# DLRM tower: seven one-hot tables in every block, table staging moved into buffers not yet in use, four equal MLP groups, and a reordered interleave of work

A Trainium2 kernel in raw Bass, reviewed for correctness before it was run.

## The reference

~~~python
import numpy as np
import jax
import jax.numpy as jnp
def _softmax(x, axis=-1):
    return jax.nn.softmax(x, axis=axis)
def _gelu(x):
    return jax.nn.gelu(x, approximate=True)
def _silu(x):
    return jax.nn.silu(x)
def _sigmoid(x):
    return jax.nn.sigmoid(x)
def _layernorm(x, axis=-1, eps=1e-05):
    m = jnp.mean(x, axis=axis, keepdims=True)
    v = jnp.var(x, axis=axis, keepdims=True)
    return (x - m) / jnp.sqrt(v + eps)
def _scatter_add(tgt, idx, src, axis=0):
    return tgt.at[idx].add(src)
def _segment_sum(src, seg, n):
    return jax.ops.segment_sum(src, seg, n)
kernel_name = 'mk_dlrm_tower_d1_rec_r8_ca6f78'
def setup_inputs(seed: int=0):
    np.random.seed(seed)
    _w = jnp.asarray
    def _rec_inputs():
        import jax
        import jax.numpy as jnp
        _tk = jax.random.key(seed)
        ids = jnp.stack([jax.random.randint(jax.random.fold_in(_tk, 200 + f), (2048,), 0, v, jnp.int32) for f, v in enumerate([1000, 12500, 1250, 125000, 1250, 1250, 1250, 1000, 1000, 12500, 1000, 1250, 1250, 1250, 1250, 1000, 1250, 12500, 12500, 1250, 1250, 1250, 1000, 1000, 1250, 1250])], axis=1)
        tbl_0 = 0.05 * jax.random.normal(jax.random.fold_in(_tk, 500 + 0), (1000, 128), jnp.float32)
        tbl_1 = 0.05 * jax.random.normal(jax.random.fold_in(_tk, 500 + 1), (12500, 128), jnp.float32)
        tbl_2 = 0.05 * jax.random.normal(jax.random.fold_in(_tk, 500 + 2), (1250, 128), jnp.float32)
        tbl_3 = 0.05 * jax.random.normal(jax.random.fold_in(_tk, 500 + 3), (125000, 128), jnp.float32)
        tbl_4 = 0.05 * jax.random.normal(jax.random.fold_in(_tk, 500 + 4), (1250, 128), jnp.float32)
        tbl_5 = 0.05 * jax.random.normal(jax.random.fold_in(_tk, 500 + 5), (1250, 128), jnp.float32)
        tbl_6 = 0.05 * jax.random.normal(jax.random.fold_in(_tk, 500 + 6), (1250, 128), jnp.float32)
        tbl_7 = 0.05 * jax.random.normal(jax.random.fold_in(_tk, 500 + 7), (1000, 128), jnp.float32)
        tbl_8 = 0.05 * jax.random.normal(jax.random.fold_in(_tk, 500 + 8), (1000, 128), jnp.float32)
        tbl_9 = 0.05 * jax.random.normal(jax.random.fold_in(_tk, 500 + 9), (12500, 128), jnp.float32)
        tbl_10 = 0.05 * jax.random.normal(jax.random.fold_in(_tk, 500 + 10), (1000, 128), jnp.float32)
        tbl_11 = 0.05 * jax.random.normal(jax.random.fold_in(_tk, 500 + 11), (1250, 128), jnp.float32)
        tbl_12 = 0.05 * jax.random.normal(jax.random.fold_in(_tk, 500 + 12), (1250, 128), jnp.float32)
        tbl_13 = 0.05 * jax.random.normal(jax.random.fold_in(_tk, 500 + 13), (1250, 128), jnp.float32)
        tbl_14 = 0.05 * jax.random.normal(jax.random.fold_in(_tk, 500 + 14), (1250, 128), jnp.float32)
        tbl_15 = 0.05 * jax.random.normal(jax.random.fold_in(_tk, 500 + 15), (1000, 128), jnp.float32)
        tbl_16 = 0.05 * jax.random.normal(jax.random.fold_in(_tk, 500 + 16), (1250, 128), jnp.float32)
        tbl_17 = 0.05 * jax.random.normal(jax.random.fold_in(_tk, 500 + 17), (12500, 128), jnp.float32)
        tbl_18 = 0.05 * jax.random.normal(jax.random.fold_in(_tk, 500 + 18), (12500, 128), jnp.float32)
        tbl_19 = 0.05 * jax.random.normal(jax.random.fold_in(_tk, 500 + 19), (1250, 128), jnp.float32)
        tbl_20 = 0.05 * jax.random.normal(jax.random.fold_in(_tk, 500 + 20), (1250, 128), jnp.float32)
        tbl_21 = 0.05 * jax.random.normal(jax.random.fold_in(_tk, 500 + 21), (1250, 128), jnp.float32)
        tbl_22 = 0.05 * jax.random.normal(jax.random.fold_in(_tk, 500 + 22), (1000, 128), jnp.float32)
        tbl_23 = 0.05 * jax.random.normal(jax.random.fold_in(_tk, 500 + 23), (1000, 128), jnp.float32)
        tbl_24 = 0.05 * jax.random.normal(jax.random.fold_in(_tk, 500 + 24), (1250, 128), jnp.float32)
        tbl_25 = 0.05 * jax.random.normal(jax.random.fold_in(_tk, 500 + 25), (1250, 128), jnp.float32)
        _rk = jax.random.fold_in(_tk, 7)
        r_dense_features = -0.000520686 + 1.00062 * jax.random.normal(jax.random.fold_in(_rk, 101), (2048, 128), jnp.float32)
        W_top1 = 0.0405887 * jax.random.normal(jax.random.fold_in(_tk, 801), (607, 512), jnp.float32)
        W_top2 = 0.0441942 * jax.random.normal(jax.random.fold_in(_tk, 802), (512, 256), jnp.float32)
        W_top3 = 0.0625 * jax.random.normal(jax.random.fold_in(_tk, 803), (256, 1), jnp.float32)
        b_top1 = jnp.zeros((512,), jnp.float32)
        b_top2 = jnp.zeros((256,), jnp.float32)
        return (r_dense_features, ids, tbl_0, tbl_1, tbl_2, tbl_3, tbl_4, tbl_5, tbl_6, tbl_7, tbl_8, tbl_9, tbl_10, tbl_11, tbl_12, tbl_13, tbl_14, tbl_15, tbl_16, tbl_17, tbl_18, tbl_19, tbl_20, tbl_21, tbl_22, tbl_23, tbl_24, tbl_25, W_top1, b_top1, W_top2, b_top2, W_top3)
    r_dense_features, ids, tbl_0, tbl_1, tbl_2, tbl_3, tbl_4, tbl_5, tbl_6, tbl_7, tbl_8, tbl_9, tbl_10, tbl_11, tbl_12, tbl_13, tbl_14, tbl_15, tbl_16, tbl_17, tbl_18, tbl_19, tbl_20, tbl_21, tbl_22, tbl_23, tbl_24, tbl_25, W_top1, b_top1, W_top2, b_top2, W_top3 = _rec_inputs()
    def _L0_rec_setup():
        import jax, jax.numpy as jnp
        import numpy as np
        B, F, D = (2048, 26, 128)
        key = jax.random.key(seed)
        k1, k2 = jax.random.split(key)
        dense_features = jax.random.normal(k1, (B, D), dtype=jnp.float32)
        sparse_values = jax.random.normal(k2, (B, F, D), dtype=jnp.float32)
        return {'dense_features': dense_features, 'sparse_values': sparse_values}
    _L0_rec_all = _L0_rec_setup()
    _L0_rec_in = {k: v for k, v in _L0_rec_all.items() if k in ()}
    del _L0_rec_all
    return {'r_dense_features': r_dense_features, 'ids': ids, 'tbl_0': tbl_0, 'tbl_1': tbl_1, 'tbl_2': tbl_2, 'tbl_3': tbl_3, 'tbl_4': tbl_4, 'tbl_5': tbl_5, 'tbl_6': tbl_6, 'tbl_7': tbl_7, 'tbl_8': tbl_8, 'tbl_9': tbl_9, 'tbl_10': tbl_10, 'tbl_11': tbl_11, 'tbl_12': tbl_12, 'tbl_13': tbl_13, 'tbl_14': tbl_14, 'tbl_15': tbl_15, 'tbl_16': tbl_16, 'tbl_17': tbl_17, 'tbl_18': tbl_18, 'tbl_19': tbl_19, 'tbl_20': tbl_20, 'tbl_21': tbl_21, 'tbl_22': tbl_22, 'tbl_23': tbl_23, 'tbl_24': tbl_24, 'tbl_25': tbl_25, 'W_top1': W_top1, 'b_top1': b_top1, 'W_top2': W_top2, 'b_top2': b_top2, 'W_top3': W_top3}
def reference(r_dense_features, ids, tbl_0, tbl_1, tbl_2, tbl_3, tbl_4, tbl_5, tbl_6, tbl_7, tbl_8, tbl_9, tbl_10, tbl_11, tbl_12, tbl_13, tbl_14, tbl_15, tbl_16, tbl_17, tbl_18, tbl_19, tbl_20, tbl_21, tbl_22, tbl_23, tbl_24, tbl_25, W_top1, b_top1, W_top2, b_top2, W_top3):
    import jax
    import jax.numpy as jnp
    def _L0_rec_ref(dense_features, sparse_values):
        import jax, jax.numpy as jnp
        import numpy as np
        B, F, D = (2048, 26, 128)
        sd = jnp.einsum('bfd,bd->bf', sparse_values, dense_features)
        ss = jnp.einsum('bfd,bgd->bfg', sparse_values, sparse_values)
        iu, ju = jnp.triu_indices(F, k=1)
        pairs = ss[:, iu, ju]
        return jnp.concatenate([dense_features, sd, pairs], axis=1)
    e = jnp.stack([tbl_0[ids[:, 0]], tbl_1[ids[:, 1]], tbl_2[ids[:, 2]], tbl_3[ids[:, 3]], tbl_4[ids[:, 4]], tbl_5[ids[:, 5]], tbl_6[ids[:, 6]], tbl_7[ids[:, 7]], tbl_8[ids[:, 8]], tbl_9[ids[:, 9]], tbl_10[ids[:, 10]], tbl_11[ids[:, 11]], tbl_12[ids[:, 12]], tbl_13[ids[:, 13]], tbl_14[ids[:, 14]], tbl_15[ids[:, 15]], tbl_16[ids[:, 16]], tbl_17[ids[:, 17]], tbl_18[ids[:, 18]], tbl_19[ids[:, 19]], tbl_20[ids[:, 20]], tbl_21[ids[:, 21]], tbl_22[ids[:, 22]], tbl_23[ids[:, 23]], tbl_24[ids[:, 24]], tbl_25[ids[:, 25]]], axis=1)
    z = _L0_rec_ref(r_dense_features, e)
    z = z.reshape(z.shape[0], -1)
    h = jnp.concatenate([z, r_dense_features], axis=1)
    h = jnp.maximum(h @ W_top1 + b_top1, 0.0)
    h = jnp.maximum(h @ W_top2 + b_top2, 0.0)
    y = h @ W_top3
    return y
_drawn_inputs = setup_inputs
def setup_inputs(seed=0):
    import zlib
    import numpy as np
    out = dict(_drawn_inputs(seed))
    spreads = {'b_top1': (0.0, 0.1), 'b_top2': (0.0, 0.1)}
    factors = {}
    for name, (base, spread) in spreads.items():
        noise = np.random.default_rng([zlib.crc32(name.encode()), seed]).standard_normal(out[name].shape)
        drawn = base * np.exp(spread * noise) if base else spread * noise
        out[name] = jnp.asarray(drawn.astype(out[name].dtype))
    for name, factor in factors.items():
        out[name] = (out[name] * factor).astype(out[name].dtype)
    return out
~~~

## The kernel before

This version gave wrong values:

~~~text
output 0 (2048, 1): relative error 4.688e-01 (under 2e-2 is asked for); farthest at (233, 0): -0.5428476333618164 for 0.7468392848968506
~~~

~~~python
from contextlib import ExitStack
import concourse.bass as bass
from concourse import mybir
F32 = mybir.dt.float32
F32R = mybir.dt.float32r
I32 = mybir.dt.int32
ALU = mybir.AluOpType
ACT = mybir.ActivationFunctionType
P = 128
D = 128
QUAD = 32
J = P // QUAD
BANK = 512
BLOCK = 4
E_RING = 10
X_SLOTS = 2
HOT_RING = 4
GATHER_GROUP = 4
HOT_TABLES = [4, 7, 7, 5]
ONE_HOT_ROWS = 1000
ALONE = 0
GROUPS = [4, 4, 4, 2, 2]
def runs(positions):
    out = []
    for i, x in enumerate(positions):
        if out and x == out[-1][1] + out[-1][2]:
            out[-1][2] += 1
        else:
            out.append([i, x, 1])
    return out
def dlrm_kernel(nc, dense, ids, id_columns, tables, w1, b1, w2, b2, w3, out):
    B = dense.shape[0]
    TILES = B // P
    F = len(tables)
    V = F + 1
    PAIRS = V * (V - 1) // 2
    N1, N2 = w2.shape
    M1, M2 = N1 // P, N2 // P
    CH = 3
    PC = PAIRS // CH
    assert PC * CH == PAIRS and PC <= P and sum(GROUPS) == TILES and B == P * TILES
    hot = [f for f in range(F) if tables[f].shape[0] == ONE_HOT_ROWS]
    KR = 125
    KC = ONE_HOT_ROWS // KR
    NH = max(HOT_TABLES)
    BLOCKS = TILES // BLOCK
    assert len(hot) >= NH and len(HOT_TABLES) == BLOCKS
    units = [(n, i) for n in range(BLOCKS) for i in range(HOT_TABLES[n])]
    units_to = [sum(HOT_TABLES[:n]) for n in range(BLOCKS + 1)]
    UNITS = len(units)
    first_unit = [units.index(next(x for x in units if x[1] == i)) for i in range(NH)]
    members = []
    for t in range(TILES):
        arrive = [0] + [f + 1 for f in range(F) if f not in hot[:HOT_TABLES[t // BLOCK]]]
        members.append([arrive[g:g + GATHER_GROUP] for g in range(0, len(arrive), GATHER_GROUP)])
    group_at = [sum(len(m) for m in members[:t]) for t in range(TILES)]
    ring_rows = [0] * E_RING
    gathers_by = []
    for k, m in enumerate(m for tile in members for m in tile):
        ring_rows[k % E_RING] += len(m) - (0 in m)
        gathers_by.append(ring_rows[k % E_RING])
    XW = P * V
    PAD = QUAD - V
    first_pair = [g * (V - 1) - g * (g - 1) // 2 for g in range(V)]
    g_first = [sum(GROUPS[:g]) for g in range(len(GROUPS))]
    g_last = [g_first[g] + GROUPS[g] - 1 for g in range(len(GROUPS))]
    group_of = [g for g, w in enumerate(GROUPS) for _ in range(w)]
    STEPS = UNITS * KC
    def steps_before(t):
        n, k = divmod(t, BLOCK)
        here, then = units_to[min(n + 1, BLOCKS)] * KC, units_to[min(n + 2, BLOCKS)] * KC
        return here + (then - here) * k // BLOCK
    BURSTS = 4
    FILLS = [range(r, min(r + J, V - 1)) for r in range(0, V - 1, J)]
    rows_of = lambda g: [("rows", g, r) for r in FILLS]
    pairs_of = lambda g: [("pairs", g, c) for c in range(CH)]
    layer1_of = lambda g: [("layer1", g, m) for m in range(M1)]
    layer2_of = lambda g: [("layer2", g, m) for m in range(M2)]
    layer3_of = lambda g: [("layer3", g, 0)]
    after = {(t, i): [] for t in range(TILES) for i in range(BURSTS)}
    before = {t: [] for t in range(TILES + 1)}
    for g, e in enumerate(g_last):
        left = TILES - 1 - e
        if left >= 4:
            after[e + 1, 0] += rows_of(g)[:4]
            after[e + 1, 1] += rows_of(g)[4:]
            after[e + 1, 2] += pairs_of(g)[:1]
            after[e + 1, 3] += pairs_of(g)[1:]
            if left > 4:
                places = [(e + 2, 0), (e + 2, 2), (e + 3, 0), (e + 3, 2), (e + 4, 0), (e + 4, 2), (e + 5, 3)]
            else:
                places = [(e + 2, 0), (e + 2, 1), (e + 2, 2), (e + 2, 3), (e + 3, 1), (e + 3, 2), (e + 3, 3)]
            for place, part in zip(places, layer1_of(g) + layer2_of(g) + layer3_of(g)):
                after[place].append(part)
        else:
            before[e + 1] += rows_of(g) + pairs_of(g) + layer1_of(g) + layer2_of(g) + layer3_of(g)
    def mixed(picks, others):
        out = []
        for n, piece in enumerate(others):
            out += picks[len(picks) * n // len(others):len(picks) * (n + 1) // len(others)] + [piece]
        return out if others else list(picks)
    def steps_after(t, i):
        s0, s1 = steps_before(t), steps_before(t + 1)
        return min(s1, s0 - (-(s1 - s0) // BURSTS) * (i + 1))
    def between(t, i):
        picks = [("pick", t, s) for s in range(steps_after(t, i - 1), steps_after(t, i))]
        turns = [("turn", t + 1, g) for g in range(2 * i, 2 * i + 2)
                 if t + 1 < TILES - ALONE and g < len(members[t + 1])]
        return mixed(picks, turns + after[t, i])
    def at_first():
        out = []
        for s in range(steps_before(0)):
            out.append(("pick", 0, s))
            out += [("turn", 0, g) for g in range(len(members[0]))
                    if s + 1 == steps_before(0) * (4 * len(members[0]) + 6 * (g + 1)) // (10 * len(members[0]))]
        return out
    def at_start_of(t):
        return before[t] + [("turn", t, g) for g in range(len(members[t]) if TILES - ALONE <= t < TILES else 0)]
    use_at = {}
    for t in range(TILES + 1):
        for piece in before[t] + [x for i in range(BURSTS) for x in after.get((t, i), [])]:
            use_at[piece] = len(use_at)
    ctx = ExitStack()
    with ctx:
        def sb(name, shape, dt=F32):
            return ctx.enter_context(nc.sbuf_tensor(name, shape, dt))
        def sem(name):
            return ctx.enter_context(nc.semaphore(name))
        ident = sb("ident", [P, P])
        ids_sb = sb("ids_sb", [P, TILES * F], I32)
        row_of_i = sb("row_of_i", [P, KC], I32)
        row_of = sb("row_of", [P, KC])
        rows_in = sb("rows_in", [P, E_RING, GATHER_GROUP, D])
        vecs = sb("vecs", [P, X_SLOTS, XW + PAD])
        tab_hi = sb("tab_hi", [P, NH, KC, D], F32R)
        tab_lo = sb("tab_lo", [P, NH, KC, D], F32R)
        id_rows = sb("id_rows", [P, 2, BANK], I32)
        hots = sb("hots", [P, HOT_RING, BANK], F32R)
        picked = sb("picked", [P, 2, NH, BANK])
        gram = sb("gram", [P, V - 1, BLOCK, QUAD])
        pairs_row = sb("pairs_row", [P, J, PAIRS])
        pairs_col = sb("pairs_col", [P, CH, BLOCK, J, QUAD])
        dense_col = sb("dense_col", [P, 2, BLOCK, P])
        w1_dense = sb("w1_dense", [P, 2, N1])
        w1_pairs = sb("w1_pairs", [P, CH, N1])
        w2_sb = sb("w2_sb", [P, M1, N2])
        w3_sb = sb("w3_sb", [P, M2])
        b1_sb = sb("b1_sb", [P, M1])
        b2_sb = sb("b2_sb", [P, M2])
        h1 = sb("h1", [P, M1, BANK])
        h2 = sb("h2", [P, M2, BANK])
        y_sb = sb("y_sb", [P, TILES])
        stage = [h1[:, 2 * s:2 * s + 2, :].rearrange("p a n -> p (a n)")[0:KR, 0:KC * D] for s in range(2)]
        turn_ps = ctx.enter_context(nc.psum_tensor("turn_ps", [P, BANK], F32))
        gram_ps = [ctx.enter_context(nc.psum_tensor(f"gram_ps{i}", [P, BANK], F32)) for i in range(2)]
        mlp_ps = [ctx.enter_context(nc.psum_tensor(f"mlp_ps{i}", [P, BANK], F32)) for i in range(2)]
        pick_ps = [ctx.enter_context(nc.psum_tensor(f"pick_ps{i}", [P, BANK], F32)) for i in range(2)]
        ids_ps = ctx.enter_context(nc.psum_tensor("ids_ps", [P, BANK], F32))
        ids_landed = sem("ids_landed")
        landed = [sem(f"landed{s}") for s in range(E_RING)]
        dense_landed = [sem(f"dense_landed{s}") for s in range(2)]
        table_landed = [sem(f"table_landed{s}") for s in range(2)]
        id_rows_landed = [sem(f"id_rows_landed{s}") for s in range(2)]
        weights_landed = sem("weights_landed")
        ident_ready = sem("ident_ready")
        row_of_made = sem("row_of_made")
        row_of_ready = sem("row_of_ready")
        pads_zero = sem("pads_zero")
        w1_added = sem("w1_added")
        table_hi = sem("table_hi")
        table_lo = sem("table_lo")
        turned = sem("turned")
        turn_taken = sem("turn_taken")
        vecs_ready = sem("vecs_ready")
        ids_shown = sem("ids_shown")
        hot_made = sem("hot_made")
        hot_used = sem("hot_used")
        pick_taken = sem("pick_taken")
        gram_done = sem("gram_done")
        gram_taken = sem("gram_taken")
        bank_full = [sem(f"bank_full{i}") for i in range(2)]
        bank_taken = [sem(f"bank_taken{i}") for i in range(2)]
        y_stored = sem("y_stored")
        WEIGHT_LOADS = 2 + CH + 4
        block = ctx.enter_context(nc.Block())
        def wait_taken(eng, number):
            eng.wait_ge(bank_taken[number % 2], number // 2 + 1)
        def slot_vecs(t):
            return vecs[:, t % X_SLOTS, 0:XW].rearrange("p (s v) -> p s v", v=V)
        def unit_ids(u):
            n, i = units[u]
            return id_columns[hot[i]:hot[i] + 1, n * BANK:(n + 1) * BANK].to_broadcast([P, BANK])
        def units_shown(t):
            return min(UNITS, -(-min(STEPS, steps_before(t + 1) + HOT_RING) // KC))
        @block.sync
        def _(sp):
            sp.dma_start(ids_sb[:, :], ids.rearrange("(p t) f -> p (t f)", t=TILES)).then_inc(ids_landed, 16)
            def load_dense(t):
                k = group_at[t]
                if k >= E_RING:
                    sp.wait_ge(turned, k - E_RING + 1)
                sp.dma_start(rows_in[:, k % E_RING, 0, :],
                             dense.rearrange("(p t) d -> t p d", t=TILES)[t]).then_inc(dense_landed[t % 2], 16)
            def load_ids(u):
                if u >= 2:
                    sp.wait_ge(ids_shown, u - 1)
                sp.dma_start(id_rows[:, u % 2, :], unit_ids(u)).then_inc(id_rows_landed[u % 2], 16)
            def load_table(i):
                if i >= 2:
                    sp.wait_ge(table_lo, i - 1)
                sp.dma_start(stage[i % 2], tables[hot[i]].rearrange("(p c) d -> p (c d)", c=KC)
                             ).then_inc(table_landed[i % 2], 16)
            def load_unit(u):
                for i in range(NH):
                    if first_unit[i] == u + 1:
                        load_table(i)
                load_ids(u)
            load_table(0)
            load_unit(0)
            load_unit(1)
            load_dense(0)
            load_dense(1)
            sp.dma_start(w1_dense[:, 0, :], w1[0:D, :]).then_inc(weights_landed, 16)
            sp.dma_start(w1_dense[:, 1, :], w1[D + PAIRS:2 * D + PAIRS, :]).then_inc(weights_landed, 16)
            for c in range(CH):
                sp.dma_start(w1_pairs[0:PC, c, :], w1[D + c * PC:D + (c + 1) * PC, :]).then_inc(weights_landed, 16)
            sp.dma_start(w2_sb[:, :, :], w2.rearrange("(k p) n -> p k n", p=P)).then_inc(weights_landed, 16)
            sp.dma_start(w3_sb[:, :], w3.rearrange("(k p) n -> p (k n)", p=P),
                         allow_slow_non_contiguous=True).then_inc(weights_landed, 16)
            sp.dma_start(b1_sb[:, :], b1.rearrange("(k p) -> p k", p=P),
                         allow_slow_non_contiguous=True).then_inc(weights_landed, 16)
            sp.dma_start(b2_sb[:, :], b2.rearrange("(k p) -> p k", p=P),
                         allow_slow_non_contiguous=True).then_inc(weights_landed, 16)
            for u in range(2, units_to[1]):
                load_unit(u)
            u = units_to[1]
            for t in range(TILES):
                while u < units_shown(t):
                    load_unit(u)
                    u += 1
                if t + 2 < TILES:
                    load_dense(t + 2)
            wait_taken(sp, use_at["layer3", len(GROUPS) - 1, 0])
            sp.dma_start(out.rearrange("(p t) n -> p (t n)", t=TILES), y_sb[:, :]).then_inc(y_stored, 16)
            sp.wait_ge(y_stored, 16)
        @block.gpsimd
        def _(pool):
            nc.gpsimd.memset(ident[:, :], 0.0).then_inc(row_of_made, 1)
            pool.wait_ge(row_of_made, 1)
            nc.gpsimd.affine_select(out=ident[:, :], in_=ident[:, :], compare_op=ALU.not_equal, fill=1.0, base=0,
                                    pattern=[[-1, P]], channel_multiplier=1).then_inc(ident_ready, 1)
            nc.gpsimd.iota(row_of_i[:, :], [[1, KC]], base=0, channel_multiplier=KC).then_inc(row_of_made, 1)
            pool.wait_ge(ids_landed, 16)
            for t in range(TILES):
                for g, group in enumerate(members[t]):
                    k = group_at[t] + g
                    if k >= E_RING:
                        pool.wait_ge(turned, k - E_RING + 1)
                    for i, pos in enumerate(group):
                        if pos == 0:
                            continue
                        f = pos - 1
                        nc.gpsimd.indirect_dma_start(
                            rows_in[:, k % E_RING, i, :], None, tables[f],
                            bass.IndirectOffsetOnAxis(ap=ids_sb[:, t * F + f:t * F + f + 1], axis=0),
                        ).then_inc(landed[k % E_RING], 16)
        @block.tensor
        def _(pe):
            def take_bank(number):
                if number >= 2:
                    wait_taken(pe, number - 2)
                return number % 2
            def turn(t, g):
                k = group_at[t] + g
                pe.wait_ge(landed[k % E_RING], 16 * gathers_by[k])
                if g == 0:
                    pe.wait_ge(dense_landed[t % 2], 16 * (t // 2 + 1))
                if k >= 1:
                    pe.wait_ge(turn_taken, k)
                for i in range(len(members[t][g])):
                    mm = nc.tensor.transpose(turn_ps[:, i * P:(i + 1) * P],
                                             rows_in[:, k % E_RING, i, :], ident[:, :])
                mm.then_inc(turned, 1)
            def pick(s):
                u, c = divmod(s, KC)
                i = units[u][1]
                if u == first_unit[i] and c == 0:
                    pe.wait_ge(table_lo, i + 1)
                    pe.wait_ge(table_hi, i + 1)
                if c == 0 and u >= 2:
                    pe.wait_ge(pick_taken, u - 1)
                pe.wait_ge(hot_made, s + 1)
                nc.tensor.matmul(pick_ps[u % 2][:, :], tab_hi[0:KR, i, c, :], hots[0:KR, s % HOT_RING, :],
                                 start=(c == 0), stop=False)
                nc.tensor.matmul(pick_ps[u % 2][:, :], tab_lo[0:KR, i, c, :], hots[0:KR, s % HOT_RING, :],
                                 start=False, stop=(c == KC - 1)).then_inc(hot_used, 1)
            def products(t, i):
                flat = vecs[:, t % X_SLOTS, :]
                h, q0 = divmod(i * QUAD // BURSTS, QUAD // 2)
                if i == 0:
                    pe.wait_ge(vecs_ready, t + 1)
                if t >= 1 and q0 == 0:
                    pe.wait_ge(gram_taken, 2 * (t - 1) + h + 1)
                for q in range(q0, q0 + QUAD // BURSTS):
                    for j in range(J):
                        s = QUAD * j + QUAD // 2 * h + q
                        mm = nc.tensor.matmul(gram_ps[h][QUAD * j:QUAD * (j + 1), q * V:(q + 1) * V],
                                              flat[:, s * V:s * V + QUAD], flat[:, s * V:(s + 1) * V],
                                              start=True, stop=True)
                if q == QUAD // 2 - 1:
                    mm.then_inc(gram_done, 1)
            def rows(g, fill):
                w = GROUPS[g] * QUAD
                if fill[0] == 0:
                    pe.wait_ge(gram_taken, 2 * (g_last[g] + 1))
                b = take_bank(use_at["rows", g, fill])
                for i, f in enumerate(fill):
                    mm = nc.tensor.transpose(mlp_ps[b][0:w, i * P:(i + 1) * P],
                                             gram[:, f, 0:GROUPS[g], :].rearrange("p k q -> p (k q)"), ident[:, :])
                mm.then_inc(bank_full[b], 1)
            def pairs(g, c):
                w = GROUPS[g] * QUAD
                if c == 0:
                    wait_taken(pe, use_at["rows", g, FILLS[-1]])
                b = take_bank(use_at["pairs", g, c])
                for j in range(J):
                    mm = nc.tensor.transpose(mlp_ps[b][0:PC, j * w:(j + 1) * w],
                                             pairs_row[0:w, j, c * PC:(c + 1) * PC], ident[0:w, 0:w])
                mm.then_inc(bank_full[b], 1)
            def layer1(g, m):
                n = GROUPS[g] * P
                if g == 0 and m == 0:
                    pe.wait_ge(w1_added, 1)
                    pe.wait_ge(weights_landed, 16 * WEIGHT_LOADS)
                if m == 0:
                    pe.wait_ge(vecs_ready, g_last[g] + 1)
                    wait_taken(pe, use_at["pairs", g, CH - 1])
                b = take_bank(use_at["layer1", g, m])
                nc.tensor.matmul(mlp_ps[b][:, 0:n], w1_dense[:, 0, m * P:(m + 1) * P],
                                 dense_col[:, g % 2, 0:GROUPS[g], :].rearrange("p k s -> p (k s)"),
                                 start=True, stop=False)
                for c in range(CH):
                    mm = nc.tensor.matmul(
                        mlp_ps[b][:, 0:n], w1_pairs[0:PC, c, m * P:(m + 1) * P],
                        pairs_col[0:PC, c, 0:GROUPS[g], :, :].rearrange("p k j q -> p (k j q)"),
                        start=False, stop=(c == CH - 1))
                mm.then_inc(bank_full[b], 1)
            def layer2(g, m):
                n = GROUPS[g] * P
                b = take_bank(use_at["layer2", g, m])
                for k in range(M1):
                    wait_taken(pe, use_at["layer1", g, k])
                    mm = nc.tensor.matmul(mlp_ps[b][:, 0:n], w2_sb[:, k, m * P:(m + 1) * P], h1[:, k, 0:n],
                                          start=(k == 0), stop=(k == M1 - 1))
                mm.then_inc(bank_full[b], 1)
            def layer3(g, _):
                b = take_bank(use_at["layer3", g, 0])
                for m in range(M2):
                    wait_taken(pe, use_at["layer2", g, m])
                for k in range(GROUPS[g]):
                    for m in range(M2):
                        mm = nc.tensor.matmul(mlp_ps[b][:, k:k + 1], h2[:, m, k * P:(k + 1) * P], w3_sb[:, m:m + 1],
                                              start=(m == 0), stop=(m == M2 - 1))
                mm.then_inc(bank_full[b], 1)
            share = {"pick": lambda t, s: pick(s), "turn": turn, "rows": rows, "pairs": pairs, "layer1": layer1,
                     "layer2": layer2, "layer3": layer3}
            pe.wait_ge(ident_ready, 1)
            pe.wait_ge(pads_zero, X_SLOTS)
            for name, x, y in at_first():
                share[name](x, y)
            for t in range(TILES):
                for name, x, y in at_start_of(t):
                    share[name](x, y)
                for i in range(BURSTS):
                    products(t, i)
                    for name, x, y in between(t, i):
                        share[name](x, y)
            for name, x, y in at_start_of(TILES):
                share[name](x, y)
        @block.vector
        def _(dve):
            def bank_ready(number):
                dve.wait_ge(bank_full[number % 2], number // 2 + 1)
                return number % 2
            def low_half(i):
                dve.wait_ge(table_landed[i % 2], 16 * (i // 2 + 1))
                dve.wait_ge(table_hi, i + 1)
                nc.vector.tensor_tensor(tab_lo[0:KR, i, :, :].rearrange("p c d -> p (c d)"), stage[i % 2],
                                        tab_hi[0:KR, i, :, :].rearrange("p c d -> p (c d)"),
                                        ALU.subtract).then_inc(table_lo, 1)
            def hot(s):
                u, c = divmod(s, KC)
                if c == 0:
                    for i in range(NH):
                        if first_unit[i] == u + 1:
                            low_half(i)
                    dve.wait_ge(ids_shown, u + 1)
                if s >= HOT_RING:
                    dve.wait_ge(hot_used, s - HOT_RING + 1)
                nc.vector.tensor_scalar(hots[0:KR, s % HOT_RING, :], ids_ps[0:KR, :], row_of[0:KR, c:c + 1], None,
                                        ALU.is_equal).then_inc(hot_made, 1)
            def take_products(t, h):
                g = group_of[t]
                k = t - g_first[g]
                dve.wait_ge(gram_done, 2 * t + h + 1)
                nc.vector.tensor_copy(
                    gram[:, :, k, QUAD // 2 * h:QUAD // 2 * (h + 1)].rearrange("p g q -> p q g"),
                    gram_ps[h][:, 0:QUAD // 2 * V].rearrange("p (q g) -> p q g", g=V)[:, :, 0:V - 1],
                ).then_inc(gram_taken, 1)
            def rows(g, fill):
                w = GROUPS[g] * QUAD
                b = bank_ready(use_at["rows", g, fill])
                for i, f in enumerate(fill):
                    src = mlp_ps[b][0:w, i * P:(i + 1) * P].rearrange("p (j v) -> p j v", j=J)
                    op = nc.vector.tensor_copy(
                        pairs_row[0:w, :, first_pair[f]:first_pair[f] + V - 1 - f], src[:, :, f + 1:V])
                op.then_inc(bank_taken[b], 1)
            def pairs(g, c):
                w = GROUPS[g]
                b = bank_ready(use_at["pairs", g, c])
                nc.vector.tensor_copy(
                    pairs_col[0:PC, c, 0:w, :, :].rearrange("p k j q -> p j k q"),
                    mlp_ps[b][0:PC, 0:J * w * QUAD].rearrange("p (j k q) -> p j k q", j=J, q=QUAD),
                ).then_inc(bank_taken[b], 1)
            def pick(t, s):
                if s + HOT_RING < STEPS:
                    hot(s + HOT_RING)
            share = {"pick": pick, "rows": rows, "pairs": pairs}
            def do_share(pieces):
                for name, x, y in pieces:
                    if name in share:
                        share[name](x, y)
            for s in range(X_SLOTS):
                nc.vector.memset(vecs[:, s, XW:XW + PAD], 0.0).then_inc(pads_zero, 1)
            dve.wait_ge(row_of_made, 2)
            nc.vector.tensor_copy(row_of[:, :], row_of_i[:, :]).then_inc(row_of_ready, 1)
            dve.wait_ge(row_of_ready, 1)
            low_half(0)
            for s in range(HOT_RING):
                hot(s)
            do_share(at_first())
            dve.wait_ge(weights_landed, 16 * WEIGHT_LOADS)
            nc.vector.tensor_tensor(w1_dense[:, 0, :], w1_dense[:, 0, :], w1_dense[:, 1, :],
                                    ALU.add).then_inc(w1_added, 1)
            for t in range(TILES):
                do_share(at_start_of(t))
                for i in range(BURSTS):
                    do_share(between(t, i))
                    if (i + 1) % (BURSTS // 2) == 0:
                        take_products(t, i // (BURSTS // 2))
            do_share(at_start_of(TILES))
        @block.scalar
        def _(act):
            def high_half(i):
                act.wait_ge(table_landed[i % 2], 16 * (i // 2 + 1))
                nc.scalar.copy(tab_hi[0:KR, i, :, :].rearrange("p c d -> p (c d)"), stage[i % 2]).then_inc(table_hi, 1)
            def show_ids(u):
                for i in range(NH):
                    if first_unit[i] == u + 1:
                        high_half(i)
                act.wait_ge(id_rows_landed[u % 2], 16 * (u // 2 + 1))
                if u >= 1:
                    act.wait_ge(hot_made, KC * u)
                nc.scalar.copy(ids_ps[:, :], id_rows[:, u % 2, :]).then_inc(ids_shown, 1)
            def take_pick(u):
                n, i = units[u]
                act.wait_ge(hot_used, KC * (u + 1))
                if n >= 2:
                    act.wait_ge(vecs_ready, BLOCK * (n - 1))
                nc.scalar.copy(picked[:, n % 2, i, :], pick_ps[u % 2][:, :]).then_inc(pick_taken, 1)
            def pick(t, s):
                ahead = s + HOT_RING
                if ahead % KC == 0 and ahead < STEPS:
                    show_ids(ahead // KC)
                if s % KC == KC - 1:
                    take_pick(s // KC)
            def take_turned(t, g):
                g_of, slot = group_of[t], slot_vecs(t)
                if t >= X_SLOTS and g == 0:
                    act.wait_ge(gram_done, 2 * (t - X_SLOTS + 1))
                act.wait_ge(turned, group_at[t] + g + 1)
                if g == 0:
                    nc.scalar.copy(dense_col[:, g_of % 2, t - g_first[g_of], :], turn_ps[:, 0:P])
                for i, pos, n in runs(members[t][g]):
                    op = nc.scalar.copy(slot[:, :, pos:pos + n].rearrange("p s v -> p v s"),
                                        turn_ps[:, i * P:(i + n) * P].rearrange("p (v s) -> p v s", v=n))
                op.then_inc(turn_taken, 1)
            def place_picked(t, which):
                n, k = divmod(t, BLOCK)
                if not which:
                    return
                act.wait_ge(pick_taken, units_to[n] + which[-1] + 1)
                for i, pos, m in runs([hot[i] + 1 for i in which]):
                    i += which[0]
                    op = nc.scalar.copy(slot_vecs(t)[:, :, pos:pos + m].rearrange("p s v -> p v s"),
                                        picked[:, n % 2, i:i + m, k * P:(k + 1) * P])
                if which[-1] == HOT_TABLES[n] - 1:
                    op.then_inc(vecs_ready, 1)
            def bank_ready(number):
                act.wait_ge(bank_full[number % 2], number // 2 + 1)
                return number % 2
            def layer1(g, m):
                n = GROUPS[g] * P
                if g == 0 and m == 0:
                    act.wait_ge(table_lo, NH)
                    act.wait_ge(weights_landed, 16 * WEIGHT_LOADS)
                b = bank_ready(use_at["layer1", g, m])
                nc.scalar.activation(h1[:, m, 0:n], mlp_ps[b][:, 0:n], ACT.Relu,
                                     bias=b1_sb[:, m:m + 1]).then_inc(bank_taken[b], 1)
            def layer2(g, m):
                n = GROUPS[g] * P
                b = bank_ready(use_at["layer2", g, m])
                nc.scalar.activation(h2[:, m, 0:n], mlp_ps[b][:, 0:n], ACT.Relu,
                                     bias=b2_sb[:, m:m + 1]).then_inc(bank_taken[b], 1)
            def layer3(g, _):
                b = bank_ready(use_at["layer3", g, 0])
                nc.scalar.copy(y_sb[:, g_first[g]:g_first[g] + GROUPS[g]],
                               mlp_ps[b][:, 0:GROUPS[g]]).then_inc(bank_taken[b], 1)
            share = {"pick": pick, "turn": take_turned, "layer1": layer1, "layer2": layer2, "layer3": layer3}
            def do_share(pieces):
                for name, x, y in pieces:
                    if name in share:
                        share[name](x, y)
            high_half(0)
            show_ids(0)
            do_share(at_first())
            place_picked(0, range(HOT_TABLES[0]))
            for t in range(TILES):
                do_share(at_start_of(t))
                if TILES - ALONE <= t:
                    place_picked(t, range(HOT_TABLES[-1]))
                placed = 0
                for i in range(BURSTS):
                    do_share(between(t, i))
                    if i >= BURSTS - 2 and t + 1 < TILES - ALONE:
                        n, k = divmod(t + 1, BLOCK)
                        done = HOT_TABLES[n] if k else steps_after(t, i) // KC - units_to[n]
                        place_picked(t + 1, range(placed, done))
                        placed = done
            do_share(at_start_of(TILES))
def kernel(**inputs):
    import numpy as np
    import concourse.bacc as bacc
    from concourse.bass_utils import run_bass_kernel_spmd
    nc = bacc.Bacc("TRN2", target_bir_lowering=False, num_devices=1)
    arrays = {}
    def dram_in(name, a):
        a = np.ascontiguousarray(a)
        arrays[name] = a
        return nc.dram_tensor(name, a.shape, mybir.dt.from_np(a.dtype), kind="ExternalInput").ap()
    ids = np.asarray(inputs["ids"])
    B, F = ids.shape
    tiles = B // P
    dense = dram_in("dense", inputs["r_dense_features"])
    ids_ap = dram_in("ids", ids)
    id_columns = dram_in("id_columns", ids.reshape(P, tiles, F).transpose(2, 1, 0).reshape(F, B))
    tables = [dram_in(f"tbl_{f}", inputs[f"tbl_{f}"]) for f in range(F)]
    weights = [dram_in(n, inputs[n]) for n in ("W_top1", "b_top1", "W_top2", "b_top2", "W_top3")]
    out = nc.dram_tensor("y", (B, 1), F32, kind="ExternalOutput").ap()
    dlrm_kernel(nc, dense, ids_ap, id_columns, tables, *weights, out)
    r = run_bass_kernel_spmd(nc, [arrays], core_ids=[0])
    return r.results[0]["y"]
~~~

## The change

The kernel now takes all seven 1000-row tables through one-hot matmuls in each of the four blocks, so every tile gathers only 19 tables by DMA. All seven tables are loaded at once, each with its own semaphore, into parts of `h1`, `h2`, `gram` and `pairs_row` that hold nothing yet. In the first block the one-hots are compared straight from `id_rows`; later blocks go through `ids_ps` as before. The MLP groups become four groups of four tiles, and turns and MLP pieces are issued ahead of the picks they are mixed with.

~~~diff
--- before.py
+++ after.py
@@ -15,12 +15,12 @@
 E_RING = 10
 X_SLOTS = 2
 HOT_RING = 4
 GATHER_GROUP = 4
-HOT_TABLES = [4, 7, 7, 5]
+HOT_TABLES = [7, 7, 7, 7]
 ONE_HOT_ROWS = 1000
 ALONE = 0
-GROUPS = [4, 4, 4, 2, 2]
+GROUPS = [4, 4, 4, 4]
 def runs(positions):
     out = []
     for i, x in enumerate(positions):
         if out and x == out[-1][1] + out[-1][2]:
@@ -43,13 +43,13 @@
     KR = 125
     KC = ONE_HOT_ROWS // KR
     NH = max(HOT_TABLES)
     BLOCKS = TILES // BLOCK
-    assert len(hot) >= NH and len(HOT_TABLES) == BLOCKS
+    assert len(hot) >= NH == HOT_TABLES[0] and len(HOT_TABLES) == BLOCKS
     units = [(n, i) for n in range(BLOCKS) for i in range(HOT_TABLES[n])]
     units_to = [sum(HOT_TABLES[:n]) for n in range(BLOCKS + 1)]
     UNITS = len(units)
-    first_unit = [units.index(next(x for x in units if x[1] == i)) for i in range(NH)]
+    FIRST = units_to[1]
     members = []
     for t in range(TILES):
         arrive = [0] + [f + 1 for f in range(F) if f not in hot[:HOT_TABLES[t // BLOCK]]]
         members.append([arrive[g:g + GATHER_GROUP] for g in range(0, len(arrive), GATHER_GROUP)])
@@ -96,18 +96,18 @@
             before[e + 1] += rows_of(g) + pairs_of(g) + layer1_of(g) + layer2_of(g) + layer3_of(g)
     def mixed(picks, others):
         out = []
         for n, piece in enumerate(others):
-            out += picks[len(picks) * n // len(others):len(picks) * (n + 1) // len(others)] + [piece]
+            out += [piece] + picks[len(picks) * n // len(others):len(picks) * (n + 1) // len(others)]
         return out if others else list(picks)
     def steps_after(t, i):
         s0, s1 = steps_before(t), steps_before(t + 1)
         return min(s1, s0 - (-(s1 - s0) // BURSTS) * (i + 1))
     def between(t, i):
         picks = [("pick", t, s) for s in range(steps_after(t, i - 1), steps_after(t, i))]
         turns = [("turn", t + 1, g) for g in range(2 * i, 2 * i + 2)
                  if t + 1 < TILES - ALONE and g < len(members[t + 1])]
-        return mixed(picks, turns + after[t, i])
+        return mixed(picks, mixed(after[t, i], turns))
     def at_first():
         out = []
         for s in range(steps_before(0)):
             out.append(("pick", 0, s))
@@ -149,18 +149,22 @@
         b2_sb = sb("b2_sb", [P, M2])
         h1 = sb("h1", [P, M1, BANK])
         h2 = sb("h2", [P, M2, BANK])
         y_sb = sb("y_sb", [P, TILES])
-        stage = [h1[:, 2 * s:2 * s + 2, :].rearrange("p a n -> p (a n)")[0:KR, 0:KC * D] for s in range(2)]
+        flat = {"h1": h1[:, :, :].rearrange("p m n -> p (m n)"), "h2": h2[:, :, :].rearrange("p m n -> p (m n)"),
+                "gram": gram[:, :, :, :].rearrange("p g k q -> p (g k q)"),
+                "pairs_row": pairs_row[:, :, :].rearrange("p j n -> p (j n)")}
+        rooms = [("h1", 0), ("h1", 1), ("h2", 0), ("gram", 0), ("gram", 1), ("gram", 2), ("pairs_row", 0)]
+        stage = [flat[name][0:KR, n * KC * D:(n + 1) * KC * D] for name, n in rooms]
         turn_ps = ctx.enter_context(nc.psum_tensor("turn_ps", [P, BANK], F32))
         gram_ps = [ctx.enter_context(nc.psum_tensor(f"gram_ps{i}", [P, BANK], F32)) for i in range(2)]
         mlp_ps = [ctx.enter_context(nc.psum_tensor(f"mlp_ps{i}", [P, BANK], F32)) for i in range(2)]
         pick_ps = [ctx.enter_context(nc.psum_tensor(f"pick_ps{i}", [P, BANK], F32)) for i in range(2)]
         ids_ps = ctx.enter_context(nc.psum_tensor("ids_ps", [P, BANK], F32))
         ids_landed = sem("ids_landed")
         landed = [sem(f"landed{s}") for s in range(E_RING)]
         dense_landed = [sem(f"dense_landed{s}") for s in range(2)]
-        table_landed = [sem(f"table_landed{s}") for s in range(2)]
+        table_landed = [sem(f"table_landed{i}") for i in range(NH)]
         id_rows_landed = [sem(f"id_rows_landed{s}") for s in range(2)]
         weights_landed = sem("weights_landed")
         ident_ready = sem("ident_ready")
         row_of_made = sem("row_of_made")
@@ -201,25 +205,23 @@
                     sp.wait_ge(turned, k - E_RING + 1)
                 sp.dma_start(rows_in[:, k % E_RING, 0, :],
                              dense.rearrange("(p t) d -> t p d", t=TILES)[t]).then_inc(dense_landed[t % 2], 16)
             def load_ids(u):
-                if u >= 2:
-                    sp.wait_ge(ids_shown, u - 1)
+                if u >= 2 and u - 2 < FIRST:
+                    sp.wait_ge(hot_made, KC * (u - 1))
+                elif u >= 2:
+                    sp.wait_ge(ids_shown, u - 2 - FIRST + 1)
                 sp.dma_start(id_rows[:, u % 2, :], unit_ids(u)).then_inc(id_rows_landed[u % 2], 16)
             def load_table(i):
-                if i >= 2:
-                    sp.wait_ge(table_lo, i - 1)
-                sp.dma_start(stage[i % 2], tables[hot[i]].rearrange("(p c) d -> p (c d)", c=KC)
-                             ).then_inc(table_landed[i % 2], 16)
-            def load_unit(u):
-                for i in range(NH):
-                    if first_unit[i] == u + 1:
-                        load_table(i)
-                load_ids(u)
+                sp.dma_start(stage[i], tables[hot[i]].rearrange("(p c) d -> p (c d)", c=KC)
+                             ).then_inc(table_landed[i], 16)
             load_table(0)
-            load_unit(0)
-            load_unit(1)
+            load_ids(0)
+            load_ids(1)
+            load_table(1)
             load_dense(0)
+            for i in range(2, NH):
+                load_table(i)
             load_dense(1)
             sp.dma_start(w1_dense[:, 0, :], w1[0:D, :]).then_inc(weights_landed, 16)
             sp.dma_start(w1_dense[:, 1, :], w1[D + PAIRS:2 * D + PAIRS, :]).then_inc(weights_landed, 16)
             for c in range(CH):
@@ -230,14 +232,14 @@
             sp.dma_start(b1_sb[:, :], b1.rearrange("(k p) -> p k", p=P),
                          allow_slow_non_contiguous=True).then_inc(weights_landed, 16)
             sp.dma_start(b2_sb[:, :], b2.rearrange("(k p) -> p k", p=P),
                          allow_slow_non_contiguous=True).then_inc(weights_landed, 16)
-            for u in range(2, units_to[1]):
-                load_unit(u)
+            for u in range(2, FIRST):
+                load_ids(u)
             u = units_to[1]
             for t in range(TILES):
                 while u < units_shown(t):
-                    load_unit(u)
+                    load_ids(u)
                     u += 1
                 if t + 2 < TILES:
                     load_dense(t + 2)
             wait_taken(sp, use_at["layer3", len(GROUPS) - 1, 0])
@@ -283,9 +285,9 @@
                 mm.then_inc(turned, 1)
             def pick(s):
                 u, c = divmod(s, KC)
                 i = units[u][1]
-                if u == first_unit[i] and c == 0:
+                if u < NH and c == 0:
                     pe.wait_ge(table_lo, i + 1)
                     pe.wait_ge(table_hi, i + 1)
                 if c == 0 and u >= 2:
                     pe.wait_ge(pick_taken, u - 1)
@@ -382,23 +384,25 @@
             def bank_ready(number):
                 dve.wait_ge(bank_full[number % 2], number // 2 + 1)
                 return number % 2
             def low_half(i):
-                dve.wait_ge(table_landed[i % 2], 16 * (i // 2 + 1))
+                dve.wait_ge(table_landed[i], 16)
                 dve.wait_ge(table_hi, i + 1)
-                nc.vector.tensor_tensor(tab_lo[0:KR, i, :, :].rearrange("p c d -> p (c d)"), stage[i % 2],
+                nc.vector.tensor_tensor(tab_lo[0:KR, i, :, :].rearrange("p c d -> p (c d)"), stage[i],
                                         tab_hi[0:KR, i, :, :].rearrange("p c d -> p (c d)"),
                                         ALU.subtract).then_inc(table_lo, 1)
             def hot(s):
                 u, c = divmod(s, KC)
                 if c == 0:
-                    for i in range(NH):
-                        if first_unit[i] == u + 1:
-                            low_half(i)
-                    dve.wait_ge(ids_shown, u + 1)
+                    if u < FIRST:
+                        dve.wait_ge(id_rows_landed[u % 2], 16 * (u // 2 + 1))
+                    else:
+                        dve.wait_ge(ids_shown, u - FIRST + 1)
+                if c == HOT_RING and u + 1 < NH:
+                    low_half(u + 1)
                 if s >= HOT_RING:
                     dve.wait_ge(hot_used, s - HOT_RING + 1)
-                nc.vector.tensor_scalar(hots[0:KR, s % HOT_RING, :], ids_ps[0:KR, :], row_of[0:KR, c:c + 1], None,
+                nc.vector.tensor_scalar(hots[0:KR, s % HOT_RING, :], (id_rows[:, u % 2, :] if u < FIRST else ids_ps[:, :])[0:KR, :], row_of[0:KR, c:c + 1], None,
                                         ALU.is_equal).then_inc(hot_made, 1)
             def take_products(t, h):
                 g = group_of[t]
                 k = t - g_first[g]
@@ -451,17 +455,13 @@
             do_share(at_start_of(TILES))
         @block.scalar
         def _(act):
             def high_half(i):
-                act.wait_ge(table_landed[i % 2], 16 * (i // 2 + 1))
-                nc.scalar.copy(tab_hi[0:KR, i, :, :].rearrange("p c d -> p (c d)"), stage[i % 2]).then_inc(table_hi, 1)
+                act.wait_ge(table_landed[i], 16)
+                nc.scalar.copy(tab_hi[0:KR, i, :, :].rearrange("p c d -> p (c d)"), stage[i]).then_inc(table_hi, 1)
             def show_ids(u):
-                for i in range(NH):
-                    if first_unit[i] == u + 1:
-                        high_half(i)
                 act.wait_ge(id_rows_landed[u % 2], 16 * (u // 2 + 1))
-                if u >= 1:
-                    act.wait_ge(hot_made, KC * u)
+                act.wait_ge(hot_made, KC * u)
                 nc.scalar.copy(ids_ps[:, :], id_rows[:, u % 2, :]).then_inc(ids_shown, 1)
             def take_pick(u):
                 n, i = units[u]
                 act.wait_ge(hot_used, KC * (u + 1))
@@ -469,12 +469,17 @@
                     act.wait_ge(vecs_ready, BLOCK * (n - 1))
                 nc.scalar.copy(picked[:, n % 2, i, :], pick_ps[u % 2][:, :]).then_inc(pick_taken, 1)
             def pick(t, s):
                 ahead = s + HOT_RING
-                if ahead % KC == 0 and ahead < STEPS:
+                u, c = divmod(s, KC)
+                if ahead % KC == 0 and FIRST * KC <= ahead < STEPS:
                     show_ids(ahead // KC)
-                if s % KC == KC - 1:
-                    take_pick(s // KC)
+                if c == KC - 1:
+                    take_pick(u)
+                    if u < FIRST - 1:
+                        place_picked(0, range(u, u + 1))
+                if c == 0 and u + 2 < NH:
+                    high_half(u + 2)
             def take_turned(t, g):
                 g_of, slot = group_of[t], slot_vecs(t)
                 if t >= X_SLOTS and g == 0:
                     act.wait_ge(gram_done, 2 * (t - X_SLOTS + 1))
@@ -521,11 +526,11 @@
                 for name, x, y in pieces:
                     if name in share:
                         share[name](x, y)
             high_half(0)
-            show_ids(0)
+            high_half(1)
             do_share(at_first())
-            place_picked(0, range(HOT_TABLES[0]))
+            place_picked(0, range(FIRST - 1, FIRST))
             for t in range(TILES):
                 do_share(at_start_of(t))
                 if TILES - ALONE <= t:
                     place_picked(t, range(HOT_TABLES[-1]))
~~~

## The check

The check is the build for the chip, then a run in the instruction-level simulator with its race detector on. The run must end, and the outputs must be finite and agree with the reference within bounds. The ways it can end:

A. it passes
B. a data race: two accesses to the same memory (SBUF, PSUM or DRAM) that nothing orders, a PSUM bank conflict among them
C. a semaphore race: a wait that different increments can meet, or an increment or clear that is not ordered with a wait and can change what the wait sees
D. deadlock or hang: instructions wait on each other for ever, whether the build finds the cycle, the simulator stops, or the run times out
E. NaN or inf turns up in an output or on the way
F. wrong values: finite, but they differ from the reference by more than the check allows
G. a read of memory that was never written or still holds another tile's data, or an access out of bounds
H. the build refuses the kernel: no space, an operand or instruction that the hardware rules do not allow, or a check of the builder such as low-precision accumulation
I. the chip stops the program with an error

## The review, before the run

**The earlier wrong values.** With groups 4,4,4,2,2, group 3 ran whole in `before[14]`. Its layer1 overwrote `h1` columns 0:256 before layer2 of group 2 at (14,1) and (14,2) had read them. That spoils tiles 8 and 9, and row 233 is tile 9 (233 mod 16). Tile 14's turn also replaced tile 8's slice of `dense_col[:, 0]` before layer1(2) read it.

With `GROUPS = [4, 4, 4, 4]`, group 2 runs layer1 at t=13 and layer2/3 at t=14, and group 3 runs in `before[16]`. `dense_col` buffer 1 is refilled from t=11; layer1(1) ends at (10,2). Buffer 0 is refilled from t=7; layer1(0) ends at (6,2). Both faults are gone.

**Staging rooms.** A room is 1024 columns. `h1` holds 2048 (two rooms), `h2` 1024 (one), `gram` 3328 (three), `pairs_row` 1404 (one).
- `gram` is first written by `take_products(0,0)`. It waits for `gram_done`, and the PE has by then passed `table_lo` and `table_hi` up to 7 at unit 6.
- `pairs_row` is first written at t=4.
- `h1` and `h2` are guarded by `act.wait_ge(table_lo, NH)`.
- Each table's DMA has its own semaphore, which both reading engines wait for.

**`id_rows`.** Unit u reuses the slot of u-2.
- For u-2 < 7 the load waits for `hot_made` at `KC * (u - 1)`, the last compare of unit u-2. Units 7 and 8 wait for 48 and 56.
- Unit 9 waits for `ids_shown` 1, which is unit 7 shown.
- Landed counts agree: unit 7 waits for 64 after loads 1, 3, 5, 7; unit 8 waits for 80.

**`ids_ps`.** It is first written for unit 7, at ACT pick 52, after `hot_made` 56 (DVE pick 51). DVE's `hot(56)` in pick 52 waits for `ids_shown` 1. There is no cycle.

**Table halves.** ACT makes `high_half` 0 and 1 first, then u+2 at step 8u. DVE makes `low_half(u+1)` inside pick 8u, when ACT's matching copy lies in pick 8(u-1) or before the loop. The last `high_half` is at step 32 and the last `low_half` at `hot(44)`. All fall within the 56 steps of `at_first()`.

**Placement of tile 0.** `place_picked(0, range(u, u + 1))` covers tables 0..5 without an increment. The later `range(FIRST - 1, FIRST)` places table 6 and gives the one `vecs_ready`, after the last turn (step 55). At t=3 the split is 110//8-7 = 6, then 7. The total is 16, as layer1 of group 3 needs.

**Turns.** There are five groups per tile. The last turn falls in burst 2, before the placement in that burst, so `vecs_ready` never precedes a turn.

**New order in `mixed`.** No piece or pick is lost, and the order of MLP pieces still matches `use_at`. All engines walk the same list. Every PE wait refers to an earlier piece, and every consumer wait to the same or an earlier one.

**SP queue.** Iteration t loads ids through `units_shown(t)` (10 for t=0), then dense t+2. Nothing in tile t needs a later SP entry.

**PSUM and SBUF.** The eight banks are unchanged, with each reader and writer ordered. SBUF allocations are unchanged, at about 200 KiB per partition. No use of `first_unit` or `load_unit` remains.

**Numerics.** The hi/lo float32r split is unchanged. IDs below 1000 are exact in fp32.

**Least trust.** `hot` now feeds int32 `id_rows` to `tensor_scalar` with an fp32 pointer scalar and a float32r output. The Trainium skill's VectorE: DVE Perf Modes page says integer operands are converted to fp32, exact below 2^24, and that the [P, 1] scalar is read at its own dtype. The compare should therefore be legal and exact; only a builder check on mixed types could object.

Chances: A 86%, B 3%, C 1%, D 3%, E 0.5%, F 3%, G 1%, H 2%, I 0.5%.

Forecast: A.

## The result

The version passed the check.

## Why

The printed run settles that the whole combination builds and ends, with no race reported and outputs inside the bounds. The reasons below come from the code.

**Group overlap.** The earlier version gave wrong values, farthest at row 233, which is tile 9 (233 mod 16). With groups 4,4,4,2,2, group 3 ran in `before[14]`. Its layer1 rewrote `h1` columns 0:256 before layer2 of group 2 at (14,1) read them, and those columns hold tiles 8 and 9. Semaphores ordered these accesses, only in the wrong sequence, which fits finite wrong values with no race. With `GROUPS = [4, 4, 4, 4]`, layer2(2) runs at (14,1) and (14,2), and group 3 starts in `before[16]`. `dense_col` has room too: buffer 1 is refilled from turn (12,0) in t=11, while layer1(1) ends at (10,2).

**Staging in idle buffers.** Seven rooms of 1024 columns fit: `h1` holds 2048, `h2` 1024, `gram` 3328, `pairs_row` 1404. DVE is the first to overwrite the staged data in `gram` and `pairs_row`. Its own `dve.wait_ge(table_hi, i + 1)` in `low_half(6)` reaches 7, so every ACT read of a room is over. ACT overwrites `h1` and `h2` only after `act.wait_ge(table_lo, NH)`. Tables 1 to 6 could not have been staged in `hots`, since DVE fills that ring before `at_first()` begins, ahead of `low_half(1)` (not run).

**Reuse of `id_rows`.** For units 0 to 6 the reader is DVE, so the reload waits for `sp.wait_ge(hot_made, KC * (u - 1))`: 8 for unit 2, 56 for unit 8. Unit 9 waits for `ids_shown` 1. Had the old `ids_shown` wait stayed for every unit, DVE would stop at `hot(16)` for unit 2's ids. SP would hold that load for a `show_ids` that ACT reaches only at pick 52, a later step: a deadlock (not run).

**The signal for tile 0.** `take_pick(6)` falls at step 55, before turn (0,4) in the list. The guard `if u < FIRST - 1:` keeps table 6 out of that step, and `place_picked(0, range(FIRST - 1, FIRST))` gives tile 0 its only increment, after the last turn. With `u < FIRST` as the guard `vecs_ready` would rise before ACT copied turn 4 into `vecs`, and `products(0, 0)` could start too early (not run).

**The new interleave.** `mixed` still emits every piece once and keeps the order of the MLP pieces, so bank numbers from `use_at` hold. `gram` is single, yet `take_products(4, 0)` stands after `between(4, 1)`. DVE has by then waited on `bank_full` for all seven `rows(0)` fills.

**Supply of ids.** Before tile 1 the kernel needs hots up to step 70 + 4, that is 10 units, and `units_shown(0)` is 10. The later tiles follow the same formula.

**What stays open.** No run changes the groups alone. Row 233 points to the `h1` overwrite, but the printed error does not show whether other faults added to it. Nor does the pass show which of the new waits are needed.

## On a chip

The printed pass is a simulator pass; no chip run of this version is shown, so timing and speed stay open. The compare of int32 `id_rows` with an fp32 [P, 1] scalar should be exact on the chip: the Trainium skill's page VectorE: DVE Perf Modes says integer operands are converted and are exact below 2^24, and the ids used here are below 1000. How closely the chip's float32r matmuls follow the simulator for the `tab_hi` and `tab_lo` split rests on nothing shown.

## The review in hindsight

The forecast was right. The deciding step was tracing the earlier failure to a cause, "Its layer1 overwrote `h1` columns 0:256 before layer2 of group 2", matching it to tile 9 of row 233, and then showing with trip numbers that four equal groups leave no such overlap. The counts for `id_rows` (48, 56, then `ids_shown` 1) closed the most easily broken new wait.

Two places were thinner. For `gram` the review argued through the PE's waits, although for ACT's reads DVE's own `dve.wait_ge(table_hi, i + 1)` in `low_half(6)` is nearer and also covers ACT's read of `pairs_row`, for which the review gave only the time t=4. It also did not examine the rewrite of the single `gram` at t=4 against the transposes of `rows(0)`, which the reordered list touches; the place of `take_products` after `between(t, i)` closes it. The line "Nothing in tile t needs a later SP entry" was stated with the count for t=0 only. None of this changes the result.

The place of least trust, the dtype mix in `hot`, was answered from a page and the run agreed.

## What to carry to other kernels

When a pipeline over groups is rescheduled, list for each shared buffer the trip of the last read of one group and the first write of the next. Ordered accesses in the wrong sequence can give wrong values, as the earlier version did, with no race named. When a buffer gets a new reader, make sure that its next writer is ordered after that read, for example by a wait on that reader's semaphore or on one that covers it, keep the wait for any earlier reader that remains, and recount both. When idle buffers serve as staging, find for each later writer the wait that covers every engine that read the staged data.
